# A change to a kernel

A Trainium2 kernel in Tile for eight cores. Each change is traced through the code before it is run; then its result is given, and at the end why.

## The inputs

From the reference program:

~~~python
kernel_name = 'mk_macaron_d1_jaxref_r4_77af8a'
~~~

The reference program's inputs, by name, type and shape, before any split over the cores:

~~~text
L0_attn_hidden_states: bfloat16 [8, 512, 256]
L0_attn_Wq: bfloat16 [256, 256]
L0_attn_bq: bfloat16 [256]
L0_attn_Wk: bfloat16 [256, 256]
L0_attn_bk: bfloat16 [256]
L0_attn_Wv: bfloat16 [256, 256]
L0_attn_bv: bfloat16 [256]
L0_attn_Wo: bfloat16 [256, 256]
L0_attn_bo: bfloat16 [256]
L0_attn_pos_bias: bfloat16 [16, 128, 128]
L0_ffn_macro_w: bfloat16 [256, 4]
L0_ffn_micro_w: bfloat16 [4, 256, 2]
L0_ffn_gate_w: bfloat16 [8, 256, 512]
L0_ffn_up_w: bfloat16 [8, 256, 512]
L0_ffn_down_w: bfloat16 [8, 512, 256]
~~~

## The kernel

This version passes the check below.

~~~python
import concourse.bass as bass
import concourse.tile as tile
from concourse import mybir
BF = mybir.dt.bfloat16
F16 = mybir.dt.float16
F32 = mybir.dt.float32
I32 = mybir.dt.int32
ALU = mybir.AluOpType
ACT = mybir.ActivationFunctionType
AX = mybir.AxisListType.X
C1, C2 = 96, 104
CM = 104
def input_shard_spec():
    return {"L0_attn_hidden_states": (("core_a", "core_b", "hbm"), None, None)}
def kernel(tc, ins, outs):
    nc = tc.nc
    V, S, G, T = nc.vector, nc.scalar, nc.gpsimd, nc.tensor
    x_in = ins["L0_attn_hidden_states"][0]
    W = {k[3:]: v for k, v in ins.items()}
    with (
        tc.tile_pool(name="const", bufs=1) as cp,
        tc.tile_pool(name="work", bufs=2) as wp,
        tc.tile_pool(name="hot", bufs=4) as hp,
        tc.tile_pool(name="ps", bufs=1, space=bass.MemoryType.PSUM) as pp,
    ):
        def pair():
            return pp.tile([128, 2, 512], F32, name="pair", bufs=2)
        def bank():
            return pp.tile([128, 512], F32, name="bank", bufs=2)
        def accb():
            return pp.tile([128, 512], F32, name="accb", bufs=2)
        xb = [cp.tile([128, 2, 256], BF, name=f"xb{h}") for h in range(2)]
        xr = x_in.rearrange("(t p) d -> p t d", p=128)
        nc.sync.dma_start(out=xb[0][:], in_=xr[:, 0:2, :])
        wma = cp.tile([128, 2, 4], BF, name="wma")
        nc.scalar.dma_start(out=wma[:], in_=W["ffn_macro_w"].rearrange("(k p) g -> p k g", p=128))
        wmi = cp.tile([128, 8, 2], BF, name="wmi")
        nc.scalar.dma_start(out=wmi[:], in_=W["ffn_micro_w"].rearrange("g (k p) e -> p (g k) e", p=128))
        wmi_k = wmi[:].rearrange("p (g k) e -> p k g e", k=2)
        nc.sync.dma_start(out=xb[1][:], in_=xr[:, 2:4, :])
        gw = [[cp.tile([128, 2, 512], BF, name=f"gw{g}{e}") for e in range(2)] for g in range(4)]
        uw = [[cp.tile([128, 2, 512], BF, name=f"uw{g}{e}") for e in range(2)] for g in range(4)]
        dw = [[cp.tile([128, 4, 256], BF, name=f"dw{g}{e}") for e in range(2)] for g in range(4)]
        for g in range(4):
            for e in range(2):
                nc.sync.dma_start(out=gw[g][e][:], in_=W["ffn_gate_w"][2 * g + e].rearrange("(k p) f -> p k f", p=128))
                nc.sync.dma_start(out=uw[g][e][:], in_=W["ffn_up_w"][2 * g + e].rearrange("(k p) f -> p k f", p=128))
                nc.sync.dma_start(out=dw[g][e][:], in_=W["ffn_down_w"][2 * g + e].rearrange("(k p) d -> p k d", p=128))
        wq = cp.tile([128, 2, 256], BF, name="wq")
        wk = cp.tile([128, 2, 256], BF, name="wk")
        wv = cp.tile([128, 2, 256], BF, name="wv")
        wo = cp.tile([128, 2, 256], BF, name="wo")
        for t, n in ((wq, "attn_Wq"), (wk, "attn_Wk"), (wv, "attn_Wv"), (wo, "attn_Wo")):
            nc.sync.dma_start(out=t[:], in_=W[n].rearrange("(k p) d -> p k d", p=128))
        bvec_b = cp.tile([128, 3, 2], BF, name="bvec_b")
        for i, n in enumerate(("attn_bq", "attn_bk", "attn_bv")):
            nc.sync.dma_start(out=bvec_b[:, i, :], in_=W[n].rearrange("(k p) -> p k", p=128))
        bo_b = cp.tile([128, 256], BF, name="bo_b")
        nc.sync.dma_start(out=bo_b[:], in_=W["attn_bo"][None, :].broadcast_to([128, 256]))
        bias_b = cp.tile([128, 16, 128], BF, name="bias_b")
        nc.sync.dma_start(out=bias_b[:], in_=W["attn_pos_bias"].rearrange("h q k -> q h k"))
        ops = []
        slots = {"pair": 2, "bank": 2, "acc": 2, "a": 4, "h": 4, "pe": 4, "pm": 4, "y": 4, "on": 4}
        LAT = {"PE": 0.25, "V": 0.13, "S": 0.13, "G": 0.13, "D": 0.0}
        ENG = {"V": V, "S": S, "G": G, "PE": T}
        class Res:
            def __init__(self, kind):
                self.kind, self.frees, self.tile = kind, 0, None
        class Op:
            pass
        def op(eng, dur, fn, deps=(), alloc=(), free=(), prio=0.0, table=None):
            o = Op()
            o.cand = [(e, d) for e, d in zip(eng, dur)] if isinstance(eng, (list, tuple)) else [(eng, dur)]
            o.fn, o.deps, o.prio, o.table = fn, [d for d in deps if d is not None], prio, table
            o.alloc = [alloc] if isinstance(alloc, Res) else list(alloc)
            o.free = [free] if isinstance(free, Res) else list(free)
            for r in o.free:
                r.frees += 1
            o.end = None
            o.idx = len(ops)
            ops.append(o)
            return o
        def arrival(t):
            o = op("D", 0.0, None)
            o.end, o.eng = t, "D"
            return o
        def run_order():
            avail = {k: [0.0] * n for k, n in slots.items()}
            free_at = {"PE": 1.0, "V": 1.0, "S": 1.0, "G": 1.0}
            todo = [o for o in ops if o.end is None]
            order = []
            while todo:
                best = None
                for o in todo:
                    if any(d.end is None for d in o.deps):
                        continue
                    if any(not avail[r.kind] for r in o.alloc):
                        continue
                    t = 0.0
                    for d in o.deps:
                        t = max(t, d.end + LAT[d.eng])
                    for r in o.alloc:
                        t = max(t, min(avail[r.kind]))
                    for e, d in o.cand:
                        s = max(t, free_at[e])
                        key = (round(max(s, free_at[e]), 2) + o.prio, o.idx, s + d)
                        if best is None or key[:2] < best[0][:2] or (key[:2] == best[0][:2] and key[2] < best[0][2]):
                            best = (key, o, e, s, d)
                assert best is not None, "no operation can be placed"
                _, o, e, s, d = best
                o.eng, o.end = e, s + d
                free_at[e] = o.end
                for r in o.alloc:
                    k = avail[r.kind]
                    k.remove(min(k))
                for r in o.free:
                    r.frees -= 1
                    r.last = max(getattr(r, "last", 0.0), o.end)
                    if r.frees == 0:
                        avail[r.kind].append(r.last + 0.2)
                todo.remove(o)
                order.append(o)
            return order
        def mmt(n, cols):
            return n * max(27, cols * 0.52) / 1000
        def bank(r):
            r.tile = pp.tile([128, 512], F32, name="bank", bufs=2)
            return r.tile
        def accb(r):
            r.tile = pp.tile([128, 512], F32, name="accb", bufs=2)
            return r.tile
        def pair(r):
            r.tile = pp.tile([128, 2, 512], F32, name="pair", bufs=2)
            return r.tile
        def copy(e, out, in_):
            if e is S:
                S.copy(out, in_)
            else:
                e.tensor_copy(out, in_)
        warm = cp.tile([128, 1], F32, name="warm")
        V.memset(warm[:], 0.0)
        S.activation(out=warm[:], in_=warm[:], func=ACT.Silu)
        onesb = cp.tile([128, 128], BF, name="onesb")
        V.memset(onesb[:], 1.0)
        ones16 = cp.tile([128, 128], F16, name="ones16")
        V.memset(ones16[:], 1.0)
        identb = cp.tile([128, 128], BF, name="identb")
        G.affine_select(out=identb[:], in_=onesb[:], pattern=[[1, 128]], compare_op=ALU.is_equal, fill=0.0, base=0, channel_multiplier=-1)
        pw_i = cp.tile([128, 4], I32, name="pw_i")
        G.iota(pw_i[:], [[-1, 4]], base=4, channel_multiplier=0)
        tri16 = cp.tile([128, 128], F16, name="tri16")
        G.affine_select(out=tri16[:], in_=onesb[:], pattern=[[1, 128]], compare_op=ALU.is_gt, fill=0.0, base=0, channel_multiplier=-1)
        pw = cp.tile([128, 4], F32, name="pw")
        G.tensor_copy(pw[:], pw_i[:])
        iota_i = cp.tile([128, 4 * CM], I32, name="iota_i")
        G.iota(iota_i[:], [[1, 4 * CM]], base=0, channel_multiplier=0)
        base = {}
        for C in (C1, C2):
            b_i = cp.tile([1, 8], I32, name=f"b_i{C}")
            G.iota(b_i[:], [[0, 2], [C, 4]], base=0, channel_multiplier=0)
            base[C] = cp.tile([1, 8], F16, name=f"base{C}")
            G.tensor_copy(base[C][:], b_i[:])
        iota16 = cp.tile([128, 4 * CM], F16, name="iota16")
        G.tensor_copy(iota16[:], iota_i[:])
        ident16 = cp.tile([128, 128], F16, name="ident16")
        G.tensor_copy(ident16[:], identb[:])
        ident32 = cp.tile([128, 128], F32, name="ident32")
        G.tensor_copy(ident32[:], identb[:])
        par_i = cp.tile([128, 2], I32, name="par_i")
        G.iota(par_i[:], [[16, 2]], base=16, channel_multiplier=1)
        V.tensor_scalar(out=par_i[:], in0=par_i[:], scalar1=4, scalar2=1, op0=ALU.logical_shift_right, op1=ALU.bitwise_and)
        em = cp.tile([128, 2], F32, name="em")
        V.tensor_copy(em[:], par_i[:])
        rcnt = cp.tile([128, 7], F32, name="rcnt")
        G.memset(rcnt[:], 0.5)
        G.memset(rcnt[0:64, 0:1], 1.0)
        G.memset(rcnt[64:128, 5:6], 1.0 / 3.0)
        G.memset(rcnt[0:64, 6:7], 2.0 / 3.0)
        G.memset(rcnt[64:128, 6:7], 1.0)
        vw = [cp.tile([128, 16, 17], F16, name=f"vw{w}") for w in range(7)]
        for w in range(7):
            G.memset(vw[w][:, :, 16:17], 1.0)
        ncs = cp.tile([128, 12], F32, name="ncs")
        aX = [arrival(2.6), arrival(4.0)]
        aR = arrival(3.9)
        aG, aU, aD = {}, {}, {}
        tt = 4.6
        for g in range(4):
            for e in range(2):
                for dst in (aG, aU, aD):
                    tt += 0.794
                    dst[g, e] = arrival(tt)
        aW = arrival(tt + 2.0)
        aB = arrival(tt + 5.2)
        names = iter(range(100000))
        def new(shape, dt, n):
            return cp.tile(shape, dt, name=f"{n}_{next(names)}")
        def router_mm(out, xT_k, k, start, stop):
            T.matmul(out[:, 0:4], lhsT=xT_k, rhs=wma[:, k, :], start=start, stop=stop, skip_group_check=True)
            T.matmul(out[:, 4:12].rearrange("p (g e) -> p g e", e=2), lhsT=xT_k, rhs=wmi_k[:, k], start=False, stop=stop, skip_group_check=True)
        rcs = Res("bank")
        def f_cs(_):
            b = bank(rcs)
            for k in range(2):
                T.matmul(b[:, 0:4], lhsT=onesb[:], rhs=wma[:, k, :], start=(k == 0), stop=(k == 1), skip_group_check=True)
            for k in range(2):
                T.matmul(b[:, 4:12].rearrange("p (g e) -> p g e", e=2), lhsT=onesb[:], rhs=wmi_k[:, k], start=(k == 0), stop=(k == 1), skip_group_check=True)
        o_cs = op("PE", 0.11, f_cs, [aR], alloc=rcs)
        o_ncs = op("V", 0.08, lambda e: V.tensor_scalar(out=ncs[:], in0=rcs.tile[:, 0:12], scalar1=-1.0, scalar2=None, op0=ALU.mult), [o_cs], free=rcs)
        def stats(xt, mv, t, deps):
            st = new([128, 6], F32, "st")
            o = op("V", 0.34, lambda e: V.bn_stats(out=st[:], in_=xt), deps)
            return op("V", 0.075, lambda e: V.bn_aggr(out=mv[:, t, :], in_=st[:]), [o])
        def rsqrt(mv, deps):
            rstd, var, half, sq = (new([128, 2], F32, n) for n in ("rstd", "var", "half", "sq"))
            sh = new([128, 2], I32, "sh")
            o1 = op("V", 0.07, lambda e: V.tensor_scalar(out=var[:].unsqueeze(2), in0=mv[:, :, 1:2], scalar1=1e-5, scalar2=None, op0=ALU.add), deps)
            o2 = op("V", 0.07, lambda e: V.tensor_scalar(out=sh[:], in0=var[:].bitcast(I32), scalar1=1, scalar2=None, op0=ALU.logical_shift_right), [o1])
            o3 = op("V", 0.07, lambda e: V.tensor_scalar(out=half[:], in0=var[:], scalar1=0.5, scalar2=None, op0=ALU.mult), [o1])
            o = op("V", 0.07, lambda e: V.tensor_scalar(out=rstd[:].bitcast(I32), in0=sh[:], scalar1=-1.0, scalar2=1597463007.0, op0=ALU.mult, op1=ALU.add), [o2])
            for _ in range(3):
                def f(e):
                    for t in range(2):
                        V.scalar_tensor_tensor(out=sq[:, t:t + 1], in0=rstd[:, t:t + 1], scalar=rstd[:, t:t + 1], in1=half[:, t:t + 1], op0=ALU.mult, op1=ALU.mult)
                o = op("V", 0.26, f, [o, o3])
                o = op("V", 0.07, lambda e: V.scalar_tensor_tensor(out=rstd[:], in0=sq[:], scalar=1.5, in1=rstd[:], op0=ALU.subtract, op1=ALU.mult, reverse0=True), [o])
            return rstd, o
        def normalise(out16, xt, mv, rstd, deps, eng):
            res = []
            for t in range(2):
                def f(e, t=t):
                    e.tensor_scalar(out=out16[:, t, :], in0=xt[:, t, :], scalar1=mv[:, t, 0:1], scalar2=rstd[:, t:t + 1], op0=ALU.subtract, op1=ALU.mult)
                res.append(op(eng, [{"V": 0.26, "G": 0.6}[x] for x in eng], f, deps))
            return res
        def logits_b16(xt, lg, mv, dx, dst):
            r1, r2 = Res("bank"), Res("bank")
            def f(e):
                tv = bank(r1)[:].bitcast(BF)
                for t in range(2):
                    for k in range(2):
                        T.transpose(tv[:, (2 * t + k) * 128:(2 * t + k + 1) * 128], xt[:, t, k * 128:(k + 1) * 128], identb[:])
            o = op("PE", 0.43, f, [dx], alloc=r1)
            xT = new([128, 4, 128], BF, "xT")
            o = op("S", 0.48, lambda e: S.copy(xT[:].rearrange("p a b -> p (a b)"), r1.tile[:].bitcast(BF)[:, 0:512]), [o], free=r1)
            def f2(e):
                r_ps = bank(r2)
                for t in range(2):
                    for k in range(2):
                        router_mm(r_ps[:, t * 12:(t + 1) * 12], xT[:, 2 * t + k, :], k, t == 0 and k == 0, k == 1)
            o = op("PE", 0.22, f2, [o, aR], alloc=r2)
            def f3(e):
                for t in range(2):
                    V.scalar_tensor_tensor(out=lg[:, t, :], in0=ncs[:], scalar=mv[:, t, 0:1], in1=r2.tile[:, t * 12:(t + 1) * 12], op0=ALU.mult, op1=ALU.add)
            return op("V", 0.29, f3, [o, o_ncs] + dst, free=r2)
        def logits_f32(xt, t, lg, mv, dx, dst):
            r1, r2 = Res("bank"), Res("bank")
            def f(e):
                b = bank(r1)
                for k in range(2):
                    T.transpose(b[:, k * 128:(k + 1) * 128], xt[:, t, k * 128:(k + 1) * 128], ident32[:])
            o = op("PE", 0.6, f, [dx], alloc=r1)
            hi = new([128, 2, 128], F16, "hi")
            lo = new([128, 2, 128], F16, "lo")
            oh = op("S", 0.3, lambda e: S.copy(hi[:].rearrange("p a b -> p (a b)"), r1.tile[:, 0:256]), [o], free=r1)
            ol = op("V", 0.33, lambda e: V.tensor_tensor(out=lo[:].rearrange("p a b -> p (a b)"), in0=r1.tile[:, 0:256], in1=hi[:].rearrange("p a b -> p (a b)"), op=ALU.subtract), [oh], free=r1)
            def f2(e):
                b = bank(r2)
                for i, part in enumerate((hi, lo)):
                    for k in range(2):
                        router_mm(b[:, 0:12], part[:, k, :], k, i == 0 and k == 0, i == 1 and k == 1)
            o = op("PE", 0.22, f2, [oh, ol], alloc=r2)
            return op("V", 0.15, lambda e: V.scalar_tensor_tensor(out=lg[:, t, :], in0=ncs[:], scalar=mv[:, t, 0:1], in1=r2.tile[:, 0:12], op0=ALU.mult, op1=ALU.add), [o] + dst, free=r2)
        class State:
            pass
        def route(xt, lg, mv, C, dlg, dst, xeng):
            NS = 4 * C
            st = State()
            st.C = C
            mx, gm, slot, wm = (new([128, 2, 1], F32, n) for n in ("mx", "gm", "slot", "wm"))
            ge = new([128, 2, 4], F32, "ge")
            oh = new([128, 2, 4], F16, "oh")
            junk = new([128, 2, 4], F32, "junk")
            xn = new([128, 2, 256], F16, "xn")
            P = new([128, 2, NS], F16, "P")
            xg = st.xg = new([128, 2, NS], F16, "xg")
            o_mx = op("V", 0.08, lambda e: V.tensor_reduce(out=mx[:], in_=lg[:, :, 0:4], axis=AX, op=ALU.max), dlg)
            def f(e):
                for t in range(2):
                    V.scalar_tensor_tensor(out=ge[:, t, :], in0=lg[:, t, 0:4], scalar=mx[:, t, :], in1=pw[:], op0=ALU.is_ge, op1=ALU.mult)
            o = op("V", 0.27, f, [o_mx])
            o = op("V", 0.08, lambda e: V.tensor_reduce(out=gm[:], in_=ge[:], axis=AX, op=ALU.max), [o])
            o_oh = op("V", 0.08, lambda e: V.tensor_tensor(out=oh[:], in0=ge[:], in1=gm[:].broadcast_to([128, 2, 4]), op=ALU.is_equal), [o])
            r = Res("bank")
            def f(e):
                b = bank(r)
                T.matmul(b[:, 0:8], lhsT=ones16[0:1, :], rhs=base[C][:], start=True, stop=False, skip_group_check=True)
                T.matmul(b[:, 0:8], lhsT=tri16[:], rhs=oh[:].rearrange("p a b -> p (a b)"), start=False, stop=False, skip_group_check=True)
                T.matmul(b[:, 4:8], lhsT=ones16[:], rhs=oh[:, 0, :], start=False, stop=True, skip_group_check=True)
            o = op("PE", 0.1, f, [o_oh], alloc=r)
            def f(e):
                for t in range(2):
                    V.scalar_tensor_tensor(out=junk[:, t, :], in0=r.tile[:, 4 * t:4 * t + 4], scalar=1.0, in1=oh[:, t, :], op0=ALU.mult, op1=ALU.mult, accum_out=slot[:, t, :])
            o_sl = op("V", 0.28, f, [o], free=r)
            rstd, o_r = rsqrt(mv, dst)
            o_xn = normalise(xn, xt, mv, rstd, [o_r], xeng)
            o_P = []
            for t in range(2):
                o_P.append(op("V", 0.23, lambda e, t=t: V.tensor_scalar(out=P[:, t, :], in0=iota16[:, 0:NS], scalar1=slot[:, t, :], scalar2=None, op0=ALU.is_equal), [o_sl]))
            st.o_xg = []
            for k in range(2):
                rg = Res("bank")
                def f(e, k=k, rg=rg):
                    b = bank(rg)
                    for t in range(2):
                        T.matmul(b[:, 0:NS], lhsT=xn[:, t, k * 128:(k + 1) * 128], rhs=P[:, t, :], start=(t == 0), stop=(t == 1))
                o = op("PE", mmt(2, NS), f, o_xn + o_P, alloc=rg)
                st.o_xg.append(op(["V", "S"], [0.46, 0.38], lambda e, k=k, rg=rg: copy(e, xg[:, k, :], rg.tile[:, 0:NS]), [o], free=rg))
            rp = Res("bank")
            def f(e):
                pv = bank(rp)[:].bitcast(F16)
                for g in range(4):
                    for t in range(2):
                        T.transpose(pv[0:C, g * 256 + t * 128:g * 256 + (t + 1) * 128], P[:, t, g * C:(g + 1) * C], ident16[:])
            o = op("PE", 0.6, f, o_P, alloc=rp)
            Pt = st.Pt = new([128, 4, 256], F16, "Pt")
            st.o_Pt = op(["S", "V"], [0.9, 1.1], lambda e: copy(e, Pt[0:C].rearrange("p a b -> p (a b)"), rp.tile[:].bitcast(F16)[0:C, 0:1024]), [o], free=rp)
            s3 = new([128, 2, 3], F32, "s3")
            m4 = new([128, 2, 2, 4], F32, "m4")
            sg = new([128, 2, 3], F32, "sg")
            den = new([128, 2, 2], F32, "den")
            we = new([128, 2, 2], F16, "we")
            w1 = op("G", 0.13, lambda e: G.tensor_copy(s3[:, :, 0:1], mx[:]), [o_mx])
            def f(e):
                for t in range(2):
                    G.tensor_tensor(out=m4[:, t], in0=lg[:, t, 4:12].rearrange("p (g e) -> p e g", e=2), in1=oh[:, t, :].unsqueeze(1).broadcast_to([128, 2, 4]), op=ALU.mult)
            w2 = op("G", 0.32, f, [o_oh])
            w2 = op("V", 0.085, lambda e: V.tensor_reduce(out=s3[:, :, 1:3], in_=m4[:], axis=AX, op=ALU.add), [w2])
            w2 = op("G", 0.15, lambda e: G.tensor_tensor(out=s3[:], in0=s3[:], in1=rstd[:].unsqueeze(2).broadcast_to([128, 2, 3]), op=ALU.mult), [w1, w2, o_r])
            w2 = op("S", 0.1, lambda e: S.activation(out=sg[:], in_=s3[:], func=ACT.Tanh, scale=0.5), [w2])
            w2 = op("G", 0.16, lambda e: G.tensor_scalar(out=sg[:], in0=sg[:], scalar1=0.5, scalar2=0.5, op0=ALU.mult, op1=ALU.add), [w2])
            def f(e):
                G.tensor_scalar(out=den[:, :, 0:1], in0=sg[:, :, 0:1], scalar1=1e-9, scalar2=None, op0=ALU.add)
                G.tensor_tensor(out=den[:, :, 1:2], in0=sg[:, :, 1:2], in1=sg[:, :, 2:3], op=ALU.add)
                G.tensor_scalar(out=den[:, :, 1:2], in0=den[:, :, 1:2], scalar1=1e-9, scalar2=None, op0=ALU.add)
            w2 = op("G", 0.6, f, [w2])
            w2 = op("V", 0.09, lambda e: V.reciprocal(out=den[:], in_=den[:]), [w2])
            def f(e):
                G.tensor_tensor(out=wm[:], in0=sg[:, :, 0:1], in1=den[:, :, 0:1], op=ALU.mult)
                G.tensor_tensor(out=wm[:], in0=wm[:], in1=den[:, :, 1:2], op=ALU.mult)
                G.tensor_scalar(out=wm[:], in0=wm[:], scalar1=0.5, scalar2=None, op0=ALU.mult)
                G.tensor_tensor(out=we[:], in0=sg[:, :, 1:3], in1=wm[:].broadcast_to([128, 2, 2]), op=ALU.mult)
            w2 = op("G", 1.0, f, [w2])
            rw = Res("bank")
            def f(e):
                b = bank(rw)
                for g in range(4):
                    for t in range(2):
                        T.matmul(b[0:C, 2 * g:2 * g + 2], lhsT=P[:, t, g * C:(g + 1) * C], rhs=we[:, t, :], start=(t == 0), stop=(t == 1))
            o = op("PE", 0.25, f, [w2] + o_P, alloc=rw)
            wsl = st.wsl = new([128, 8], F32, "wsl")
            st.o_wsl = op("V", 0.075, lambda e: V.tensor_copy(wsl[0:C, :], rw.tile[0:C, 0:8]), [o], free=rw)
            return st
        def experts(st, g, racc, deps=()):
            C, xg = st.C, st.xg
            sl = slice(g * C, (g + 1) * C)
            ry, ryt = Res("bank"), Res("y")
            yt = {}
            dn, silus = [], []
            for e in range(2):
                rgu, ra, rh = Res("pair"), Res("a"), Res("h")
                at = {}
                def fg(_, e=e, rgu=rgu):
                    gu = pair(rgu)
                    for f in range(4):
                        for k in range(2):
                            T.matmul(gu[:, 0, f * C:(f + 1) * C], lhsT=gw[g][e][:, k, f * 128:(f + 1) * 128], rhs=xg[:, k, sl], start=(k == 0), stop=(k == 1))
                def fu(_, e=e, rgu=rgu):
                    for f in range(4):
                        for k in range(2):
                            T.matmul(rgu.tile[:, 1, f * C:(f + 1) * C], lhsT=uw[g][e][:, k, f * 128:(f + 1) * 128], rhs=xg[:, k, sl], start=(k == 0), stop=(k == 1))
                og = op("PE", mmt(8, C), fg, [aG[g, e]] + st.o_xg, alloc=rgu)
                ou = op("PE", mmt(8, C), fu, [aU[g, e], og])
                def fs(_, rgu=rgu, at=at):
                    at["a"] = hp.tile([128, 4 * CM], F16, name="a")
                    S.activation(out=at["a"][:, 0:4 * C], in_=rgu.tile[:, 0, 0:4 * C], func=ACT.Silu)
                def fm(_, rgu=rgu, at=at):
                    at["h"] = hp.tile([128, 4 * CM], F16, name="h")
                    V.tensor_tensor(out=at["h"][:, 0:4 * C], in0=at["a"][:, 0:4 * C], in1=rgu.tile[:, 1, 0:4 * C], op=ALU.mult)
                os = op("S", 0.06 + 4 * C * 0.00083, fs, [og] + list(deps), alloc=ra)
                om = op("V", 0.065 + 4 * C * 0.00104, fm, [os, ou], alloc=rh, free=[rgu, ra])
                def fd(_, e=e, at=at):
                    if e == 0:
                        bank(ry)
                    for f in range(4):
                        T.matmul(ry.tile[0:C, e * 256:(e + 1) * 256], lhsT=at["h"][:, f * C:(f + 1) * C], rhs=dw[g][e][:, f, :], start=(f == 0), stop=(f == 3))
                dn.append(op("PE", mmt(4, 256), fd, [om, aD[g, e]] + dn, alloc=[ry] if e == 0 else [], free=rh))
                silus.append(os)
            def fy0(_):
                yt["y0"] = hp.tile([128, 256], F32, name="y0")
                S.activation(out=yt["y0"][0:C, :], in_=ry.tile[0:C, 0:256], func=ACT.Copy, scale=st.wsl[0:C, 2 * g:2 * g + 1])
            def fy(_):
                yt["y"] = hp.tile([128, 256], F16, name="y")
                V.scalar_tensor_tensor(out=yt["y"][0:C, :], in0=ry.tile[0:C, 256:512], scalar=st.wsl[0:C, 2 * g + 1:2 * g + 2], in1=yt["y0"][0:C, :], op0=ALU.mult, op1=ALU.add)
            o = op("S", 0.36, fy0, dn + [st.o_wsl], alloc=ryt)
            o = op("V", 0.4, fy, [o], free=ry)
            def fc(_):
                if racc.tile is None:
                    accb(racc)
                for t in range(2):
                    T.matmul(racc.tile[:, t * 256:(t + 1) * 256], lhsT=st.Pt[0:C, g, t * 128:(t + 1) * 128], rhs=yt["y"][0:C, :], start=(g == 0 and t == 0), stop=(g == 3), skip_group_check=True)
            oc = op("PE", mmt(2, 256), fc, [o, st.o_Pt, getattr(racc, "lastop", None)], alloc=[racc] if g == 0 else [], free=ryt)
            racc.lastop = oc
            return silus, oc
        xnT = cp.tile([128, 2, 512], F16, name="xnT")
        q16 = cp.tile([128, 2, 512], F16, name="q16")
        kz = [cp.tile([128, 2, 512], F16, name=f"kz{i}") for i in range(2)]
        x1 = [cp.tile([128, 2, 256], F32, name=f"x1_{h}") for h in range(2)]
        x2 = [cp.tile([128, 2, 256], F32, name=f"x2_{h}") for h in range(2)]
        ctxT = cp.tile([128, 2, 512], F16, name="ctxT")
        boT = cp.tile([128, 256], F32, name="boT")
        outb = [cp.tile([128, 2, 256], BF, name=f"outb{h}") for h in range(2)]
        every = [cp.tile([128, 8, 2, 256], BF, name=f"every{h}") for h in range(2)]
        bvec = cp.tile([128, 3, 2], F32, name="bvec")
        bq4 = cp.tile([128, 2], F32, name="bq4")
        bvrep = cp.tile([128, 2, 128], BF, name="bvrep")
        st1 = []
        for hf in range(2):
            lg = new([128, 2, 12], F32, "lg")
            mv = new([128, 2, 2], F32, "mv")
            ds = [stats(xb[hf][:, t, :], mv, t, [aX[hf]]) for t in range(2)]
            dl = logits_b16(xb[hf], lg, mv, aX[hf], ds)
            st1.append(route(xb[hf], lg, mv, C1, [dl], ds, ["V"] if hf == 0 else ["G"]))
        def f_bias_consts(_):
            G.tensor_copy(bvec[:], bvec_b[:])
            G.tensor_scalar(out=bq4[:], in0=bvec[:, 0, :], scalar1=0.25, scalar2=None, op0=ALU.mult)
            G.tensor_copy(bvrep[:], bvec_b[:, 2, :].unsqueeze(2).broadcast_to([128, 2, 128]))
        o_bc = op("G", 0.8, f_bias_consts, [aW])
        rbo = Res("bank")
        def f_bo(_):
            b = bank(rbo)
            for c in range(2):
                T.matmul(b[:, 0:256], lhsT=bvrep[:, c, :], rhs=wo[:, c, :], start=(c == 0), stop=(c == 1))
        o_bo = op("PE", 0.27, f_bo, [o_bc], alloc=rbo)
        o_bo = op("V", 0.33, lambda e: V.tensor_tensor(out=boT[:], in0=rbo.tile[:, 0:256], in1=bo_b[:], op=ALU.add), [o_bo], free=rbo)
        racc1 = [Res("acc") for _ in range(2)]
        silu1, o_x1 = [], {}
        o_vw = {}
        o_qk = {}
        o_x1b = {}
        def residual1(hf, oc):
            res = []
            for t in range(2):
                res.append(op("V", 0.33, lambda e, t=t: V.tensor_tensor(out=x1[hf][:, t, :], in0=xb[hf][:, t, :], in1=racc1[hf].tile[:, t * 256:(t + 1) * 256], op=ALU.add), [oc], free=racc1[hf]))
            o_x1[hf] = res
        def attn_proj(hf):
            mv = new([128, 2, 2], F32, "mv")
            ds = [stats(x1[hf][:, t, :], mv, t, [o_x1[hf][t]]) for t in range(2)]
            rstd, o_r = rsqrt(mv, ds)
            xn2 = new([128, 2, 256], F16, "xn2")
            o_xn = normalise(xn2, x1[hf], mv, rstd, [o_r], ["V"])
            o_x1b[hf] = op("G", 1.2, lambda e: G.tensor_tensor(out=x1[hf][:], in0=x1[hf][:], in1=boT[:].unsqueeze(1).broadcast_to([128, 2, 256]), op=ALU.add), o_xn + [o_bo])
            tok = slice(hf * 256, hf * 256 + 256)
            rt = Res("bank")
            def f(e):
                tv = bank(rt)[:].bitcast(F16)
                for k in range(2):
                    for t in range(2):
                        T.transpose(tv[:, k * 256 + t * 128:k * 256 + (t + 1) * 128], xn2[:, t, k * 128:(k + 1) * 128], ident16[:])
            o = op("PE", 0.3, f, o_xn, alloc=rt)
            o_xT = op(["S", "V"], [0.5, 0.6], lambda e: copy(e, xnT[:, :, tok], rt.tile[:].bitcast(F16)[:, 0:512].rearrange("p (k t) -> p k t", k=2)), [o], free=rt)
            o_qk[hf] = []
            for c in range(2):
                rq = Res("bank")
                def f(e, c=c, rq=rq):
                    b = bank(rq)
                    for k in range(2):
                        T.matmul(b[:, 0:256], lhsT=wq[:, k, c * 128:(c + 1) * 128], rhs=xnT[:, k, tok], start=(k == 0), stop=(k == 1))
                    for k in range(2):
                        T.matmul(b[:, 256:512], lhsT=wk[:, k, c * 128:(c + 1) * 128], rhs=xnT[:, k, tok], start=(k == 0), stop=(k == 1))
                o = op("PE", mmt(4, 256), f, [o_xT, aW], alloc=rq)
                o_qk[hf].append(op("S", 0.3, lambda e, c=c, rq=rq: S.activation(out=q16[:, c, tok], in_=rq.tile[:, 0:256], func=ACT.Identity, bias=bq4[:, c:c + 1], scale=0.25), [o, o_bc], free=rq))
                for i in range(2):
                    o_qk[hf].append(op("V", 0.33, lambda e, c=c, i=i, rq=rq: V.tensor_scalar(out=kz[i][:, c, tok], in0=rq.tile[:, 256:512], scalar1=bvec[:, 1, c:c + 1], scalar2=em[:, i:i + 1], op0=ALU.add, op1=ALU.mult), [o, o_bc], free=rq))
            for w in ((0, 1, 2) if hf == 0 else (3, 4, 5, 6)):
                rv = Res("bank")
                def f(e, w=w, rv=rv):
                    b = bank(rv)
                    for k in range(2):
                        T.matmul(b[:, 0:256], lhsT=xnT[:, k, 64 * w:64 * w + 128], rhs=wv[:, k, :], start=(k == 0), stop=(k == 1))
                o = op("PE", mmt(2, 256), f, [o_xT, aW], alloc=rv)
                o_vw[w] = op(["S", "V"], [0.33, 0.33], lambda e, w=w, rv=rv: copy(e, vw[w][:, :, 0:16], rv.tile[:, 0:256].rearrange("p (h d) -> p h d", d=16)), [o], free=rv)
        last = {}
        for hf, g in ((0, 0), (1, 0), (0, 1), (1, 1), (0, 2), (0, 3), (1, 2), (1, 3)):
            s, oc = experts(st1[hf], g, racc1[hf])
            silu1 += s
            if g == 3:
                residual1(hf, oc)
            if (hf, g) == (0, 3):
                attn_proj(0)
        expb = cp.tile([128, 4, 4, 128], F16, name="expb")
        o_eb = {}
        for j2 in range(2):
            re = Res("pair")
            def f(e, j2=j2, re=re):
                ev = pair(re)[:].bitcast(BF)
                for jj in range(2):
                    for ci in range(4):
                        hd = 8 * (ci // 2) + 2 * (2 * j2 + jj) + ci % 2
                        T.transpose(ev[:, jj, ci * 128:(ci + 1) * 128], bias_b[:, hd, :], identb[:])
            o = op("PE", 0.55, f, [aB] + silu1, alloc=re)
            o_eb[j2] = op("S", 0.95, lambda e, j2=j2, re=re: S.activation(out=expb[:, 2 * j2:2 * j2 + 2].rearrange("p j c q -> p j (c q)"), in_=re.tile[:].bitcast(BF)[:, :, 0:512], func=ACT.Exp), [o] + silu1, free=re)
        rden = cp.tile([128, 7, 16, 1], F32, name="rden")
        exps = []
        on_t, o_on, r_on = {}, {}, {}
        def window(w):
            tok = slice(64 * w, 64 * w + 128)
            ro = Res("acc")
            pvs = []
            dq = o_qk[0] if w <= 2 else (o_qk[0] + o_qk[1] if w == 3 else o_qk[1])
            for j2 in range(2):
                rs, rpe, rpm = Res("pair"), Res("pe"), Res("pm")
                tt = {}
                def f(e, j2=j2, rs=rs):
                    s_ps = pair(rs)
                    for ci in range(4):
                        c, i = ci // 2, ci % 2
                        for jj in range(2):
                            r = slice(32 * (2 * j2 + jj), 32 * (2 * j2 + jj) + 32)
                            T.matmul(s_ps[:, jj, ci * 128:(ci + 1) * 128], lhsT=kz[i][r, c, tok], rhs=q16[r, c, tok], start=True, stop=True, skip_group_check=True)
                o = op("PE", 0.4, f, dq, alloc=rs)
                def f(e, rs=rs, tt=tt):
                    tt["pe"] = hp.tile([128, 2, 4, 128], BF, name="pe")
                    S.activation(out=tt["pe"][:].rearrange("p j c q -> p (j c q)"), in_=rs.tile[:].rearrange("p a b -> p (a b)"), func=ACT.Exp)
                oe = op("S", 0.95, f, [o] + silu1, alloc=rpe, free=rs)
                exps.append(oe)
                def f(e, j2=j2, tt=tt):
                    tt["pm"] = hp.tile([128, 2, 4, 128], BF, name="pm")
                    e.tensor_tensor(out=tt["pm"][:], in0=tt["pe"][:], in1=expb[:, 2 * j2:2 * j2 + 2], op=ALU.mult)
                o = op("V", 0.6, f, [oe, o_eb[j2]], alloc=rpm, free=rpe)
                def f(e, j2=j2, tt=tt):
                    if j2 == 0:
                        accb(ro)
                    for jj in range(2):
                        for ci in range(4):
                            h = 8 * (ci // 2) + 2 * (2 * j2 + jj) + ci % 2
                            T.matmul(ro.tile[:, h * 17:(h + 1) * 17], lhsT=tt["pm"][:, jj, ci, :], rhs=vw[w][:, h, :], start=True, stop=True, skip_group_check=True)
                pvs.append(op("PE", 0.25, f, [o, o_vw[w]] + pvs, alloc=[ro] if j2 == 0 else [], free=rpm))
            def f(e):
                V.reciprocal(out=rden[:, w], in_=ro.tile[:, 0:272].rearrange("p (h d) -> p h d", d=17)[:, :, 16:17])
            o = op("V", 0.1, f, pvs)
            r_on[w] = Res("on")
            def f(e):
                on_t[w] = hp.tile([128, 16, 16], F16, name="on")
                V.scalar_tensor_tensor(out=on_t[w][:], in0=ro.tile[:, 0:272].rearrange("p (h d) -> p h d", d=17)[:, :, 0:16], scalar=rcnt[:, w:w + 1], in1=rden[:, w].broadcast_to([128, 16, 16]), op0=ALU.mult, op1=ALU.mult)
            o_on[w] = op("V", 0.36, f, [o], alloc=r_on[w], free=ro)
        o_x2 = {}
        def merge(t):
            rc, rw = Res("bank"), Res("bank")
            ws = [w for w in (2 * t - 1, 2 * t, 2 * t + 1) if 0 <= w <= 6]
            def f(e):
                b_ps = bank(rc)
                for c in range(2):
                    for b in range(2):
                        i = 2 * t + b
                        terms = [(i - 1, 64)] if i > 0 else []
                        terms += [(i, 0)] if i < 7 else []
                        o = c * 128 + b * 64
                        for n, (m, lo) in enumerate(terms):
                            T.matmul(b_ps[:, o:o + 64], lhsT=on_t[m][:].rearrange("p h d -> p (h d)")[:, c * 128:(c + 1) * 128], rhs=ident16[:, lo:lo + 64], start=(n == 0), stop=(n == len(terms) - 1), skip_group_check=True)
            o = op("PE", 0.27, f, [o_on[w] for w in ws], alloc=rc, free=[r_on[w] for w in ws])
            o = op(["S", "V"], [0.3, 0.33], lambda e: copy(e, ctxT[:, :, t * 128:(t + 1) * 128], rc.tile[:, 0:256].rearrange("p (c q) -> p c q", c=2)), [o], free=rc)
            def f(e):
                b = bank(rw)
                for c in range(2):
                    T.matmul(b[:, 0:256], lhsT=ctxT[:, c, t * 128:(t + 1) * 128], rhs=wo[:, c, :], start=(c == 0), stop=(c == 1))
            o = op("PE", mmt(2, 256), f, [o], alloc=rw)
            o_x2[t] = op("V", 0.33, lambda e: V.tensor_tensor(out=x2[t // 2][:, t % 2, :], in0=x1[t // 2][:, t % 2, :], in1=rw.tile[:, 0:256], op=ALU.add), [o, o_x1b[t // 2]], free=rw)
        lg2 = [new([128, 2, 12], F32, "lg") for _ in range(2)]
        mv2 = [new([128, 2, 2], F32, "mv") for _ in range(2)]
        o_lg2, o_st2 = {}, {}
        def tile2(t):
            hf, t_ = t // 2, t % 2
            o_st2[t] = stats(x2[hf][:, t_, :], mv2[hf], t_, [o_x2[t]])
            o_lg2[t] = logits_f32(x2[hf], t_, lg2[hf], mv2[hf], o_x2[t], [o_st2[t]])
        attn_proj(1)
        for w in range(7):
            window(w)
            if w in (1, 3, 5):
                merge(w // 2)
        merge(3)
        st2 = []
        for hf in range(2):
            for t in (2 * hf, 2 * hf + 1):
                tile2(t)
            st2.append(route(x2[hf], lg2[hf], mv2[hf], C2, [o_lg2[2 * hf], o_lg2[2 * hf + 1]], [o_st2[2 * hf], o_st2[2 * hf + 1]], ["V"] if hf == 0 else ["G"]))
        for hf in range(2):
            racc = Res("acc")
            for g in range(4):
                _, oc = experts(st2[hf], g, racc, exps)
            op("V", 0.6, lambda e, hf=hf, racc=racc: V.tensor_tensor(out=outb[hf][:], in0=x2[hf][:], in1=racc.tile[:].rearrange("p (t d) -> p t d", t=2), op=ALU.add), [oc], free=racc)
        ET = mybir.EngineType
        with tc.manual_schedule(engines={ET.PE, ET.Activation, ET.DVE, ET.Pool}):
            for o in run_order():
                o.fn(ENG[o.eng])
        for hf in range(2):
            with tc.collective(replica_groups=[list(range(8))], shared_outs=[every[hf][:]], sems=1) as cc:
                (recv,) = cc.sems
                inc = cc.remote_dma_broadcast_einops(every[hf][:], outb[hf][:], remote_sem=recv, repeat="R p t d -> S p R t d")
                cc.wait_inc(recv, inc, acquire=[every[hf][:]])
            for t in range(2):
                for q in range(2):
                    nc.sync.dma_start(
                        out=outs[0][4 * q:4 * q + 4, (2 * hf + t) * 128:(2 * hf + t + 1) * 128, :].rearrange("b p d -> p b d"),
                        in_=every[hf][:, 4 * q:4 * q + 4, t, :])
~~~

## The check

Each version is built for the chip and then run in the instruction-level simulator with its race detector on. The run must end, and the outputs must be finite and agree with the reference within bounds. A version can fail by a data race, a semaphore race, a deadlock, NaN or inf, wrong values, a read of memory that it has not written, or a refusal by the build. The simulator fills memory that was never written with NaN and refuses most reads of bytes that still belong to an earlier tile. Tile gives a tile its slot at its first write; tiles of one tag take their slots in the order in which the code first writes them, while other ready work may be reordered; a deadlock over slots is found when the kernel is built. The race detector takes semaphore waits and drains, with what follows from them, as order. Queue order serves between TensorE's matmuls and transposes, except in the row-tile case below; on another engine it does not order a compute instruction's write after an earlier compute instruction's read, whatever the distance. It also counts as data races, when nothing orders them, two engines on one PSUM bank and 32-partition quadrant, reads included; two matmuls from different row tiles of one tiling mode into one bank and quadrant; and two Pool instructions in which different Q7 cores both read or both write the same 16 partitions, the cores being counted from each operand's start partition. A wait on an engine's compute instruction covers its earlier compute instructions. Most reads of SBUF or PSUM bytes last written under another tensor's name are refused, padding included.

## Change 1, to the kernel above

~~~diff
--- before.py
+++ after.py
@@ -60,6 +60,7 @@
         bias_b = cp.tile([128, 16, 128], BF, name="bias_b")
         nc.sync.dma_start(out=bias_b[:], in_=W["attn_pos_bias"].rearrange("h q k -> q h k"))
         ops = []
+        RANK = False
         slots = {"pair": 2, "bank": 2, "acc": 2, "a": 4, "h": 4, "pe": 4, "pm": 4, "y": 4, "on": 4}
         LAT = {"PE": 0.25, "V": 0.13, "S": 0.13, "G": 0.13, "D": 0.0}
         ENG = {"V": V, "S": S, "G": G, "PE": T}
@@ -68,10 +69,10 @@
                 self.kind, self.frees, self.tile = kind, 0, None
         class Op:
             pass
-        def op(eng, dur, fn, deps=(), alloc=(), free=(), prio=0.0, table=None):
+        def op(eng, dur, fn, deps=(), alloc=(), free=(), after=()):
             o = Op()
             o.cand = [(e, d) for e, d in zip(eng, dur)] if isinstance(eng, (list, tuple)) else [(eng, dur)]
-            o.fn, o.deps, o.prio, o.table = fn, [d for d in deps if d is not None], prio, table
+            o.fn, o.deps, o.after = fn, [d for d in deps if d is not None], list(after)
             o.alloc = [alloc] if isinstance(alloc, Res) else list(alloc)
             o.free = [free] if isinstance(free, Res) else list(free)
             for r in o.free:
@@ -89,10 +90,18 @@
             free_at = {"PE": 1.0, "V": 1.0, "S": 1.0, "G": 1.0}
             todo = [o for o in ops if o.end is None]
             order = []
+            users = {}
+            for o in ops:
+                for d in o.deps:
+                    users.setdefault(d.idx, []).append(o)
+            for o in reversed(ops):
+                o.tail = max([u.tail for u in users.get(o.idx, [])], default=0.0) + min(d for _, d in o.cand) + 0.15
+            for o in ops:
+                o.rank = -o.tail if RANK else o.idx
             while todo:
                 best = None
                 for o in todo:
-                    if any(d.end is None for d in o.deps):
+                    if any(d.end is None for d in o.deps) or any(d.end is None for d in o.after):
                         continue
                     if any(not avail[r.kind] for r in o.alloc):
                         continue
@@ -101,11 +110,11 @@
                         t = max(t, d.end + LAT[d.eng])
                     for r in o.alloc:
                         t = max(t, min(avail[r.kind]))
-                    for e, d in o.cand:
-                        s = max(t, free_at[e])
-                        key = (round(max(s, free_at[e]), 2) + o.prio, o.idx, s + d)
-                        if best is None or key[:2] < best[0][:2] or (key[:2] == best[0][:2] and key[2] < best[0][2]):
-                            best = (key, o, e, s, d)
+                    e, d = min(o.cand, key=lambda c: max(t, free_at[c[0]]) + c[1])
+                    s = max(t, free_at[e])
+                    key = (round(s, 2), o.rank)
+                    if best is None or key < best[0]:
+                        best = (key, o, e, s, d)
                 assert best is not None, "no operation can be placed"
                 _, o, e, s, d = best
                 o.eng, o.end = e, s + d
@@ -211,19 +220,23 @@
             st = new([128, 6], F32, "st")
             o = op("V", 0.34, lambda e: V.bn_stats(out=st[:], in_=xt), deps)
             return op("V", 0.075, lambda e: V.bn_aggr(out=mv[:, t, :], in_=st[:]), [o])
-        def rsqrt(mv, deps):
+        def rsqrt(mv, deps, eng):
+            e = ENG[eng]
+            d = 0.075 if eng == "V" else 0.15
             rstd, var, half, sq = (new([128, 2], F32, n) for n in ("rstd", "var", "half", "sq"))
             sh = new([128, 2], I32, "sh")
-            o1 = op("V", 0.07, lambda e: V.tensor_scalar(out=var[:].unsqueeze(2), in0=mv[:, :, 1:2], scalar1=1e-5, scalar2=None, op0=ALU.add), deps)
-            o2 = op("V", 0.07, lambda e: V.tensor_scalar(out=sh[:], in0=var[:].bitcast(I32), scalar1=1, scalar2=None, op0=ALU.logical_shift_right), [o1])
-            o3 = op("V", 0.07, lambda e: V.tensor_scalar(out=half[:], in0=var[:], scalar1=0.5, scalar2=None, op0=ALU.mult), [o1])
-            o = op("V", 0.07, lambda e: V.tensor_scalar(out=rstd[:].bitcast(I32), in0=sh[:], scalar1=-1.0, scalar2=1597463007.0, op0=ALU.mult, op1=ALU.add), [o2])
+            o1 = op(eng, d, lambda _: e.tensor_scalar(out=var[:].unsqueeze(2), in0=mv[:, :, 1:2], scalar1=1e-5, scalar2=None, op0=ALU.add), deps)
+            o2 = op(eng, d, lambda _: e.tensor_scalar(out=sh[:], in0=var[:].bitcast(I32), scalar1=1, scalar2=None, op0=ALU.logical_shift_right), [o1])
+            o3 = op(eng, d, lambda _: e.tensor_scalar(out=half[:], in0=var[:], scalar1=-0.5, scalar2=None, op0=ALU.mult), [o1])
+            o = op(eng, d, lambda _: e.tensor_scalar(out=rstd[:].bitcast(I32), in0=sh[:], scalar1=-1.0, scalar2=1597463007.0, op0=ALU.mult, op1=ALU.add), [o2])
             for _ in range(3):
-                def f(e):
-                    for t in range(2):
-                        V.scalar_tensor_tensor(out=sq[:, t:t + 1], in0=rstd[:, t:t + 1], scalar=rstd[:, t:t + 1], in1=half[:, t:t + 1], op0=ALU.mult, op1=ALU.mult)
-                o = op("V", 0.26, f, [o, o3])
-                o = op("V", 0.07, lambda e: V.scalar_tensor_tensor(out=rstd[:], in0=sq[:], scalar=1.5, in1=rstd[:], op0=ALU.subtract, op1=ALU.mult, reverse0=True), [o])
+                o = op(eng, d, lambda _: e.tensor_tensor(out=sq[:], in0=rstd[:], in1=rstd[:], op=ALU.mult), [o])
+                o = op(eng, d, lambda _: e.tensor_tensor(out=sq[:], in0=sq[:], in1=half[:], op=ALU.mult), [o, o3])
+                if eng == "V":
+                    o = op(eng, d, lambda _: e.scalar_tensor_tensor(out=rstd[:], in0=sq[:], scalar=1.5, in1=rstd[:], op0=ALU.add, op1=ALU.mult), [o])
+                else:
+                    o = op(eng, d, lambda _: e.tensor_scalar(out=sq[:], in0=sq[:], scalar1=1.5, scalar2=None, op0=ALU.add), [o])
+                    o = op(eng, d, lambda _: e.tensor_tensor(out=rstd[:], in0=sq[:], in1=rstd[:], op=ALU.mult), [o])
             return rstd, o
         def normalise(out16, xt, mv, rstd, deps, eng):
             res = []
@@ -272,7 +285,7 @@
             return op("V", 0.15, lambda e: V.scalar_tensor_tensor(out=lg[:, t, :], in0=ncs[:], scalar=mv[:, t, 0:1], in1=r2.tile[:, 0:12], op0=ALU.mult, op1=ALU.add), [o] + dst, free=r2)
         class State:
             pass
-        def route(xt, lg, mv, C, dlg, dst, xeng):
+        def route(xt, lg, mv, C, dlg, dst, xeng, reng):
             NS = 4 * C
             st = State()
             st.C = C
@@ -301,7 +314,7 @@
                 for t in range(2):
                     V.scalar_tensor_tensor(out=junk[:, t, :], in0=r.tile[:, 4 * t:4 * t + 4], scalar=1.0, in1=oh[:, t, :], op0=ALU.mult, op1=ALU.mult, accum_out=slot[:, t, :])
             o_sl = op("V", 0.28, f, [o], free=r)
-            rstd, o_r = rsqrt(mv, dst)
+            rstd, o_r = rsqrt(mv, dst, reng)
             o_xn = normalise(xn, xt, mv, rstd, [o_r], xeng)
             o_P = []
             for t in range(2):
@@ -393,7 +406,7 @@
                         bank(ry)
                     for f in range(4):
                         T.matmul(ry.tile[0:C, e * 256:(e + 1) * 256], lhsT=at["h"][:, f * C:(f + 1) * C], rhs=dw[g][e][:, f, :], start=(f == 0), stop=(f == 3))
-                dn.append(op("PE", mmt(4, 256), fd, [om, aD[g, e]] + dn, alloc=[ry] if e == 0 else [], free=rh))
+                dn.append(op("PE", mmt(4, 256), fd, [om, aD[g, e]] + dn, alloc=[ry] if e == 0 else [], free=rh, after=[st.o_wsl, st.o_Pt]))
                 silus.append(os)
             def fy0(_):
                 yt["y0"] = hp.tile([128, 256], F32, name="y0")
@@ -422,6 +435,7 @@
         every = [cp.tile([128, 8, 2, 256], BF, name=f"every{h}") for h in range(2)]
         bvec = cp.tile([128, 3, 2], F32, name="bvec")
         bq4 = cp.tile([128, 2], F32, name="bq4")
+        bke = cp.tile([128, 2, 2], F32, name="bke")
         bvrep = cp.tile([128, 2, 128], BF, name="bvrep")
         st1 = []
         for hf in range(2):
@@ -429,10 +443,12 @@
             mv = new([128, 2, 2], F32, "mv")
             ds = [stats(xb[hf][:, t, :], mv, t, [aX[hf]]) for t in range(2)]
             dl = logits_b16(xb[hf], lg, mv, aX[hf], ds)
-            st1.append(route(xb[hf], lg, mv, C1, [dl], ds, ["V"] if hf == 0 else ["G"]))
+            st1.append(route(xb[hf], lg, mv, C1, [dl], ds, ["V"] if hf == 0 else ["G"], "V" if hf == 0 else "G"))
         def f_bias_consts(_):
             G.tensor_copy(bvec[:], bvec_b[:])
             G.tensor_scalar(out=bq4[:], in0=bvec[:, 0, :], scalar1=0.25, scalar2=None, op0=ALU.mult)
+            for i in range(2):
+                G.tensor_tensor(out=bke[:, i, :], in0=bvec[:, 1, :], in1=em[:, i:i + 1].broadcast_to([128, 2]), op=ALU.mult)
             G.tensor_copy(bvrep[:], bvec_b[:, 2, :].unsqueeze(2).broadcast_to([128, 2, 128]))
         o_bc = op("G", 0.8, f_bias_consts, [aW])
         rbo = Res("bank")
@@ -452,12 +468,17 @@
             for t in range(2):
                 res.append(op("V", 0.33, lambda e, t=t: V.tensor_tensor(out=x1[hf][:, t, :], in0=xb[hf][:, t, :], in1=racc1[hf].tile[:, t * 256:(t + 1) * 256], op=ALU.add), [oc], free=racc1[hf]))
             o_x1[hf] = res
+        def kz_copy(e, out, in_, c, i):
+            if e is S:
+                S.activation(out=out, in_=in_, func=ACT.Identity, bias=bke[:, i, c:c + 1], scale=em[:, i:i + 1])
+            else:
+                V.tensor_scalar(out=out, in0=in_, scalar1=bvec[:, 1, c:c + 1], scalar2=em[:, i:i + 1], op0=ALU.add, op1=ALU.mult)
         def attn_proj(hf):
             mv = new([128, 2, 2], F32, "mv")
             ds = [stats(x1[hf][:, t, :], mv, t, [o_x1[hf][t]]) for t in range(2)]
-            rstd, o_r = rsqrt(mv, ds)
+            rstd, o_r = rsqrt(mv, ds, "G")
             xn2 = new([128, 2, 256], F16, "xn2")
-            o_xn = normalise(xn2, x1[hf], mv, rstd, [o_r], ["V"])
+            o_xn = normalise(xn2, x1[hf], mv, rstd, [o_r], ["V", "G"])
             o_x1b[hf] = op("G", 1.2, lambda e: G.tensor_tensor(out=x1[hf][:], in0=x1[hf][:], in1=boT[:].unsqueeze(1).broadcast_to([128, 2, 256]), op=ALU.add), o_xn + [o_bo])
             tok = slice(hf * 256, hf * 256 + 256)
             rt = Res("bank")
@@ -480,7 +501,7 @@
                 o = op("PE", mmt(4, 256), f, [o_xT, aW], alloc=rq)
                 o_qk[hf].append(op("S", 0.3, lambda e, c=c, rq=rq: S.activation(out=q16[:, c, tok], in_=rq.tile[:, 0:256], func=ACT.Identity, bias=bq4[:, c:c + 1], scale=0.25), [o, o_bc], free=rq))
                 for i in range(2):
-                    o_qk[hf].append(op("V", 0.33, lambda e, c=c, i=i, rq=rq: V.tensor_scalar(out=kz[i][:, c, tok], in0=rq.tile[:, 256:512], scalar1=bvec[:, 1, c:c + 1], scalar2=em[:, i:i + 1], op0=ALU.add, op1=ALU.mult), [o, o_bc], free=rq))
+                    o_qk[hf].append(op(["S", "V"], [0.3, 0.46], lambda e, c=c, i=i, rq=rq: kz_copy(e, kz[i][:, c, tok], rq.tile[:, 256:512], c, i), [o, o_bc], free=rq))
             for w in ((0, 1, 2) if hf == 0 else (3, 4, 5, 6)):
                 rv = Res("bank")
                 def f(e, w=w, rv=rv):
@@ -536,7 +557,7 @@
                 def f(e, j2=j2, tt=tt):
                     tt["pm"] = hp.tile([128, 2, 4, 128], BF, name="pm")
                     e.tensor_tensor(out=tt["pm"][:], in0=tt["pe"][:], in1=expb[:, 2 * j2:2 * j2 + 2], op=ALU.mult)
-                o = op("V", 0.6, f, [oe, o_eb[j2]], alloc=rpm, free=rpe)
+                o = op(["V", "G"], [0.6, 1.4], f, [oe, o_eb[j2]], alloc=rpm, free=rpe)
                 def f(e, j2=j2, tt=tt):
                     if j2 == 0:
                         accb(ro)
@@ -592,7 +613,7 @@
         for hf in range(2):
             for t in (2 * hf, 2 * hf + 1):
                 tile2(t)
-            st2.append(route(x2[hf], lg2[hf], mv2[hf], C2, [o_lg2[2 * hf], o_lg2[2 * hf + 1]], [o_st2[2 * hf], o_st2[2 * hf + 1]], ["V"] if hf == 0 else ["G"]))
+            st2.append(route(x2[hf], lg2[hf], mv2[hf], C2, [o_lg2[2 * hf], o_lg2[2 * hf + 1]], [o_st2[2 * hf], o_st2[2 * hf + 1]], ["V", "G"], "G"))
         for hf in range(2):
             racc = Res("acc")
             for g in range(4):
~~~

### Trace

1. Hunks in order.
 - `RANK = False` is added, and `op` loses `prio` and `table` and gains `after`.
 - `run_order` builds `users`, `tail` and `rank`, gates on `after`, and picks one engine per operation by earliest end.
 - `rsqrt` takes an engine, negates `half`, and splits each Newton step. It touches `var`, `sh`, `half`, `sq` and `rstd`, all [128,2] in SBUF.
 - `route` takes `reng`.
 - The down-projection `fd` waits on `st.o_wsl` and `st.o_Pt`.
 - `bke` [128,2,2] F32 is new and is written in `f_bias_consts`.
 - `kz_copy` may run on S or V. It reads the `rq` bank, columns 256:512, and writes `kz[i]`.
 - `attn_proj` runs `rsqrt` on G and normalises on V or G.
 - The `pm` product may run on V or G.
 - Stage-2 routes use `["V", "G"]` and "G".

2. Names. Do any callers still pass `prio` or `table`? No printed call does. `rsqrt` is called in `route` with `reng` and in `attn_proj` with "G". Both `route` calls pass the eighth argument. `experts` reads `st.o_wsl` and `st.o_Pt`, which `route` sets before it returns. All names resolve.

3. `tail`. `for o in reversed(ops)` reads `u.tail` for users. Every dependency is created before its user, so a user has a higher idx and already holds its tail. An arrival has `cand = [("D", 0.0)]`, so `min` gives 0.0. `o.rank` becomes `o.idx`. Arrivals have `end` set and never enter `todo`. Nothing fails here.

4. Emission order against data. Tile derives its waits from the traced accesses, so a reader emitted before its writer would be the danger. An operation is placed only when `d.end` is set for all `deps`, so list order follows `deps`. In `rsqrt`, o2 and o3 follow o1, and the guess follows o2. Trip 1: `sq = rstd*rstd` after the guess, then `sq*half` with `[o, o3]`, then the update. Trips 2 and 3 begin on the previous update, so each rewrite of `sq` is emitted after its last read. In `route`, the read of `rstd` carries `o_r`. This order is complete.

5. Newton sign. `half = -0.5*var`. On V, `(sq + 1.5) * rstd` gives rstd·(1.5 − 0.5·var·rstd²), which matches the old reversed subtraction. On G, `sq + 1.5` is written into `sq` and then `sq * rstd` into `rstd`, with the same value. Closures: `lambda _: e.…` takes `e` from `rsqrt`, where it is bound once per call. The values agree.

6. Is Pool legal for these instructions? All operands are in SBUF, so the PSUM ban is not touched. The G branch avoids `scalar_tensor_tensor` and uses `tensor_scalar` and `tensor_tensor`, forms that G already runs in `route`. The open point is `tensor_scalar(out=sh[:], in0=var[:].bitcast(I32), scalar1=1, … op0=ALU.logical_shift_right)` on G. The kernel's only other shift is `V.tensor_scalar(out=par_i[:]…)`, on V. The Trainium skill does not say whether Pool takes a 32-bit shift. The point stays open as a build risk (H).

7. Integer guess on G: `sh * -1.0 + 1597463007.0` into an int32 view. Computed in fp32, the constant rounds to a multiple of 128, a relative error near 1e-5 in the guess. Three Newton steps absorb it, as they would exact integer arithmetic. The result is positive and inside int32, so no NaN arises.

8. Q7 cores. Each new Pool operand starts at partition 0 and spans 128, so core k touches 16k..16k+15 in every instruction. The Pool chain on `sq` therefore never reads partitions that another core wrote. The hazard of consecutive Pool instructions in the GPSIMD page of the Trainium skill concerns cross-core partitions, which do not occur here.

9. `bke`. Who writes it before S reads it? `G.tensor_tensor(out=bke[:, i, :], in0=bvec[:, 1, :], in1=em[:, i:i + 1].broadcast_to([128, 2]))` runs for i = 0 and 1 and fills all four columns. `bvec` is copied earlier in the same function, and `em` is written by V in the prologue. The kz operation depends on `o_bc`. S computes em·x + em·b, the same as V's (x + b)·em. The bias and scale are [128,1] fp32 operands, which ScalarE accepts. The shape is [128,256] on both sides.

10. The `rq` bank. q16 on S reads columns 0:256, and two kz operations on S or V read 256:512. S and V on one bank and quadrant must be serialised even when both read. Tile's bank-level dependencies order any two engines there, and the three frees return the slot only after all three are placed.

11. `pm` on G or V. `e.tensor_tensor` uses the passed engine, on bf16 `pe` and F16 `expb` in SBUF. The `pe` and `pm` tiles have 4 slots. `alloc=rpm, free=rpe` keeps placement within them, and first writes follow the emitted list. `normalise` already calls `e.tensor_scalar` and has a G duration. No PSUM operand reaches G: the copies with candidates stay on S and V.

12. Can `after` strand a slot? Stage 1, first trips: (0,0) e0 and e1 and (1,0) e0 and e1 fill four `h`. Their `fd` wait for wsl and Pt, which need only `bank`, and `fd` takes `ry` only after the gate, so banks stay free for routing. Once wsl of half 0 is placed, `fd` e0 takes a bank and frees an `h`, and e1 follows.
 The harder case is two `ry` banks held by half 0 while all four `h` belong to half 1, which is still gated on a bank. It needs half 1 experts to overtake half 0's, but equal starts go to the lower idx and half 0's `xg` is earlier. In stage 2 half 0's eight experts also have the lower idx, so this does not form on the printed durations. A middle trip, (1,2): wsl and Pt are long placed, so the gate is inert.
 Could window scores hold both `pair` slots while exps wait for `silu1`? Scores need `o_qk[0]`, a long chain after (0,3). The remaining `og` of (1,2) and (1,3) have weights arriving by about 23.7 and a lower idx, so they go first.

13. In-place `x1 += boT` on G: `o_xn + [o_bo]` precedes it, and the stats precede `o_r`. If normalise lands on V for one t and G for the other, both are in `o_xn`. The merge reads `x1` through `o_x1b`. The order holds.

14. Weighing. Data order, slots, bank sharing and arithmetic close. The riskiest new access is S reading `bke` beside V on the `rq` bank, closed by `[o, o_bc]` and bank-level dependencies. The remaining doubt is the Pool 32-bit shift, which would show first as a build refusal. A pass is forecast, with H the main alternative.

Verdict before the run: it passes the check (chance of passing: 60 in 100).

### Result

The version was refused by the build.

~~~text
AssertionError: tensor_scalar on nc.gpsimd: op0=logical_shift_right and op1=bypass must each be one of bypass, add, subtract, mult, max, min, is_equal, is_gt, is_ge, is_le, is_lt, the Pool engine's TENSOR_SCALAR op set (neuron-cc: NCC_IXCG966 "Instruction engine check failed (Pool)"; a bit-vector op pair is a Vector-engine-only form there, NCC_IBIR766). not_equal and the bit-vector ops run on nc.vector.tensor_scalar; divide, pow, mod and abs_max on neither engine's tensor_scalar
~~~

## Trying a fix

Step 6 found this as its risk (H). The message's `op0=logical_shift_right` and `op1=bypass` are o2 in `rsqrt`, which the change put on `eng`; with "G" it is a Pool shift, outside the printed set. o2 must stay on V, while `rsqrt` otherwise keeps `eng`.

~~~diff
--- before.py
+++ after.py
@@ -227,5 +227,5 @@
             sh = new([128, 2], I32, "sh")
             o1 = op(eng, d, lambda _: e.tensor_scalar(out=var[:].unsqueeze(2), in0=mv[:, :, 1:2], scalar1=1e-5, scalar2=None, op0=ALU.add), deps)
-            o2 = op(eng, d, lambda _: e.tensor_scalar(out=sh[:], in0=var[:].bitcast(I32), scalar1=1, scalar2=None, op0=ALU.logical_shift_right), [o1])
+            o2 = op("V", 0.075, lambda _: V.tensor_scalar(out=sh[:], in0=var[:].bitcast(I32), scalar1=1, scalar2=None, op0=ALU.logical_shift_right), [o1])
             o3 = op(eng, d, lambda _: e.tensor_scalar(out=half[:], in0=var[:], scalar1=-0.5, scalar2=None, op0=ALU.mult), [o1])
             o = op(eng, d, lambda _: e.tensor_scalar(out=rstd[:].bitcast(I32), in0=sh[:], scalar1=-1.0, scalar2=1597463007.0, op0=ALU.mult, op1=ALU.add), [o2])
~~~

The only shift `rsqrt` emits is now on V, and every other operation it may put on G uses `mult` or `add`, which the message lists. `deps` order V's read of `var` and G's read of `sh`. New placement times could shift slot order, and a later refusal may have been hidden, such as the int32 guess or the mixed-type `pm` product on Pool. These risks are moderate, so a pass is more likely. Chance of passing: 77 in 100.

The patched version passed the check.

The run confirms the repair: the build accepts it and the whole check passes, so neither the G guess into int32 nor the mixed-type `pm` product, as placed, was a hidden fault (the patched version was not run on a chip). The patch cures the fault and adds no order beyond the dependencies already there. It gives up only the shift's place on G: in a G `rsqrt`, o2 now passes through V.

## Why change 1 failed

On `nc.gpsimd`, `tensor_scalar` accepts only a fixed set of arithmetic and comparison ops, and bit-vector ops belong to VectorE; the builder's assertion states this rule. Before the change, `rsqrt` wrote its shift as `V.tensor_scalar`, so no caller could send it to Pool. The generic `e = ENG[eng]` removed that protection.

On a chip. The build refuses this version, so no program exists and nothing reaches a chip.

The trace in hindsight. Step 6 reached the deciding line, quoted it, noted that the kernel's only other shift is on V, and left it as a build risk. Step 14 then outweighed it and forecast a pass. It named S reading `bke` as the riskiest access and gave too little weight to the open doubt: that G already runs `tensor_scalar` does not make every op legal in it.

The printed code gave a hint. G's `tensor_scalar` calls in the passing kernel use only mult, add and, in `normalise`, subtract, while `par_i`, filled by `G.iota`, is handed to V for its shift and mask. That suggests the restriction without stating it.

Step 6 is right that the G branch avoids `scalar_tensor_tensor`, but that branch covers only the Newton update; o2 has no branch. Step 7's estimate stays relevant, because in the patched version the G guess still runs, on an `sh` that V has made.

To carry over. When a helper written for VectorE is given an engine parameter, check the ALU op of every instruction in it against the new engine: on GpSimd a `tensor_scalar` takes only the ops that the message lists, such as add, subtract, mult and some comparisons, and a shift, like any other bit-vector op, has to stay on VectorE.
